# A change to a kernel

A Trainium2 kernel in raw Bass for eight cores. Each change is traced through the code before it is run; then its result is given, and at the end why.

## The inputs

From the reference program:

~~~python
kernel_name = 'mk_seq_postln_d1_jaxref_1024_2b0b7f'
~~~

The reference program's inputs, by name, type and shape, before any split over the cores:

~~~text
L0_attn_x: float32 [4, 4096, 1024]
L0_attn_W_in: float32 [1024, 3072]
L0_attn_b_in: float32 [3072]
L0_attn_k0: float32 [1, 1024, 128]
L0_attn_k1: float32 [1, 1024, 128]
L0_attn_gamma: float32 [1024]
L0_attn_beta: float32 [1024]
L0_attn_W_out: float32 [1024, 1024]
L0_attn_b_out: float32 [1024]
L0_ffn_norm1_w: float32 [1024]
L0_ffn_w1: float32 [4096, 1024]
L0_ffn_act_scale: float32 [1]
L0_ffn_act_bias: float32 [1]
L0_ffn_norm2_w: float32 [4096]
L0_ffn_w2: float32 [1024, 4096]
~~~

## The kernel

This version passes the check below. Parts that the changes do not touch are left out, as marked.

~~~python
import numpy as np
import ml_dtypes
import concourse.bass as bass
import concourse.mybir as mybir
from concourse.bass_utils import run_bass_kernel_spmd
F32 = mybir.dt.float32
BF16 = mybir.dt.bfloat16
F16 = mybir.dt.float16
F8 = mybir.dt.float8e4
OP = mybir.AluOpType
ACT = mybir.ActivationFunctionType
AX = mybir.AxisListType.X
BFnp = ml_dtypes.bfloat16
D = 1024
OPROJ = 3072
HID = 4096
KS = 128
TILE = 128
NHALO = 2
NT = 16
NALL = NHALO + NT
NWELEM = float(HID * D)
# ... lines 23 to 26 left out
    S = np.asarray(sgn, np.float64).copy()
    quarter = (P % 64 == 0)
    v0 = np.select([P == 0, P == 64, P == 128, P == 192], [0.0, 1.0, 0.0, -1.0])
    S = np.where(quarter, S * v0, S)
    P = np.where(quarter, 64, P)
    return P.astype(np.float32), S.astype(np.float32)
def _host_consts():
# ... lines 34 to 38 left out
        P, S = _phase_pair(phase, np.broadcast_to(np.asarray(sgn, np.float64),
                                                  P0.shape))
# ... lines 41 to 51 left out
    fr = np.arange(128)[:, None]
    j = np.arange(128, 256)[None, :]
    ph1 = fr * j + 64
    sg1 = np.where(fr == 0, 1.0 / N, 2.0 / N) * np.ones_like(j, dtype=np.float64)
    put("winv1", ph1, sg1)
    put("nwinv1", ph1, -sg1)
    ph2 = fr * j
# ... lines 59 to 62 left out
    kk = np.arange(KS)[:, None]
    put("mc", kk * f + 64, 1.0)
    phi = kk * f
# ... lines 66 to 68 left out
    phb = kk * f + 64
    phb[:, 0:1] = 128 * kk + 64
# ... lines 71 to 73 left out
    c["ones_sq"] = np.ones((128, 128), np.float32)
    return c
_CONST_SPECS = (("trig_p", [128, 1280], BF16), ("trig_s", [128, 1280], BF16),
                ("ones_sq", [128, 128], F32))
_ENGS = ("tensor", "vector", "scalar", "gpsimd", "sync")
_DMA_LANES = {"DS": 12, "DQ": 12}
_SEMS = (("T", "V", "S", "Q")
         + tuple(f"DS{i}" for i in range(_DMA_LANES["DS"]))
         + tuple(f"DQ{i}" for i in range(_DMA_LANES["DQ"])))
_INC = {"tensor": "T", "vector": "V", "scalar": "S", "gpsimd": "Q"}
class Sch:
# ... lines 85 to 89 left out
    def _flat(toks):
        out = []
        def rec(d):
            if not d:
                return
            if isinstance(d, tuple) and len(d) == 2 and isinstance(d[0], str):
                out.append(d)
# ... lines 97 to 99 left out
        rec(tuple(toks))
        return tuple(out)
    def op(self, eng, fn, after=(), inc=True):
        sem = _INC[eng] if inc else None
        if sem:
            self.cnt[sem] += 1
        self.ops[eng].append((fn, self._flat(after), sem, 1))
        return (sem, self.cnt[sem]) if sem else None
    def dma(self, eng, out, in_, after=(), **kw):
        q = "DQ" if eng == "gpsimd" else "DS"
        sem = f"{q}{self.lane[q]}"
        self.lane[q] = (self.lane[q] + 1) % _DMA_LANES[q]
        after = self._flat(after)
        if self.cnt[sem] > 0:
            after = after + ((sem, self.cnt[sem]),)
        self.cnt[sem] += 16
        self.ops[eng].append((lambda e: e.dma_start(out=out, in_=in_, **kw), after, sem, 16))
        return (sem, self.cnt[sem])
    def everything(self):
        return tuple((s, v) for s, v in self.cnt.items() if v > 0)
    def replay(self, eng_name, e, sems):
        waited = {}
        for fn, after, sem, by in self.ops[eng_name]:
            need = {}
            for s, v in after:
# ... lines 125 to 149 left out
def build_nc():
# ... lines 151 to 156 left out
    x_halo = din("x_halo", [NHALO * TILE, D])
    hm = din("hm", [128, NHALO])
    W_in = din("W_in", [D, OPROJ])
    b_in = din("b_in", [1, OPROJ])
# ... lines 161 to 163 left out
    W_out = din("W_out", [D, D])
    b_out = din("b_out", [1, D])
    nw1_r = din("nw1_r", [1, D])
    w1_t = din("w1_t", [D, HID])
    as_i = din("as_i", [1, 1])
    ab_i = din("ab_i", [1, 1])
    nw2_r = din("nw2_r", [1, HID])
    w2_t = din("w2_t", [HID, D])
# ... lines 172 to 177 left out
    ones_sq = A("ones_sq", [128, 128], F32)
    trig = A("trig", [128, 7 * 128], BF16)
    hm_s = A("hm_s", [128, NHALO], F32)
# ... lines 181 to 184 left out
    ln = {p: A("ln" + p, [128, 5 * NALL], F32) for p in "12"}
    xp_t = [A("xp0", [128, D], BF16)]
    stat = A("stat", [128, 8 * NT], F32)
    ch = A("ch", [128, 8 * 2 * NT], F32)
    mv3 = A("mv3", [128, 5 * NT], F32)
# ... lines 190 to 192 left out
    stg = [A(f"stg{i}", [128, 1024], F32) for i in range(3)]
    stg7 = A("stg7", [128, 1024], F32)
    o_wq1 = ar.cur
    wq1 = A("wq1", [128, 8 * HID], F8)
# ... lines 197 to 200 left out
    Wo = A("Wo", [128, 8 * D], BF16)
    o_K = ar.cur
    Ktab = [[A(f"K{k}{n}", [128, D], BF16) for n in "CIB"] for k in range(2)]
# ... lines 204 to 207 left out
    xr = [A(f"xr{i}", [128, D], F32) for i in range(4)]
    o_xn = ar.cur
    xn = [A(f"xn{i}", [128, D], BF16) for i in range(2)]
# ... lines 211 to 221 left out
    xpo = A("xpo", [128, D], BF16)
# ... lines 223 to 225 left out
    stg += [A(f"stg{i}", [128, 1024], F32) for i in range(3, 7)] + [stg7]
# ... lines 227 to 231 left out
    gamma_s = A("gamma_s", [128, 8], F32)
    beta_s = A("beta_s", [128, 8], F32)
    assert ar.cur <= o_x2 + D * 2
    ar.cur = o_free
    wq2b = A("wq2b", [128, 16 * D], F8)
    ar.cur = o_free + 8 * D
    t1 = [A("t1_0", [128, D], F32)]
    sqj = [A("sqj0", [128, D], BF16)]
    q16 = [A("q16_0", [128, D], F16)]
    assert ar.cur == o_free + 8 * D * 2
    t1.append(A("t1_1", [128, D], F32))
    sqj.append(A("sqj1", [128, D], BF16))
    q16 += [A(f"q16_{i}", [128, D], F16) for i in (1, 2)]
    xp_t += [A(f"xp{i}", [128, D], BF16) for i in (1, 2)]
    xq2o = [A("xq2o0", [128, D], BF16)]
    assert ar.cur == o_free + 16 * D * 2
    nw2r = A("nw2r", [128, HID], BF16)
    xq2o.append(A("xq2o1", [128, D], BF16))
    xq1T1 = A("xq1T1", [128, D], BF16)
    assert ar.cur <= o_free + 24 * D * 2
    ar.cur = o_K
    t2f = {2: A("t2f2", [128, D], F32)}
    ar.cur = o_K + 3 * D * 2
    t2f[3] = A("t2f3", [128, D], F32)
    ar.cur = o_beff
    t2f[0], t2f[1] = (A(f"t2f{i}", [128, D], F32) for i in range(2))
    ar.cur = o_xr + 2 * D * 4
    r1s = [A(f"r1s{i}", [128, D], F32) for i in range(2)]
    ar.cur = o_xn
    xq1 = A("xq1", [128, D], BF16)
    xq1T = [A("xq1T0", [128, D], BF16), xq1T1]
    nw1r = A("nw1r", [128, D], BF16)
    ar.cur = o_v
    xq2T = [A(f"xq2T{i}", [128, D], BF16) for i in range(4)]
    assert ar.cur == o_y1
    out_t = A("outb", [128, D], F32)
    sch = Sch()
    op, dma = sch.op, sch.dma
    from contextlib import ExitStack
    ctx = ExitStack()
    ps = [ctx.enter_context(nc.psum_tensor(f"ps{i}", [128, 1024], F32)) for i in range(4)]
    sems = {s: ctx.enter_context(nc.semaphore("sem_" + s)) for s in _SEMS}
    free = {}
    F = free.get
    turn = [0, 1, 2, 3]
    def rot():
        i = turn.pop(0)
        turn.append(i)
        return i, F(f"ps{i}")
    def half(i, h):
        return ps[i][:, h * 512:(h + 1) * 512]
    def act(out, in_, func, after=(), **kw):
        return op("scalar", lambda e: e.activation(out, in_, func, **kw), after)
    def tt(out, a, b, o, after=()):
        return op("vector", lambda e: e.tensor_tensor(out, a, b, o), after)
    def ts(out, a, s1, s2, o0, o1=None, after=()):
        if o1 is None:
            return op("vector", lambda e: e.tensor_scalar(out, a, s1, None, o0), after)
        return op("vector", lambda e: e.tensor_scalar(out, a, s1, s2, o0, o1), after)
    def stt(out, a, s, b, o0, o1, after=()):
        return op("vector", lambda e: e.scalar_tensor_tensor(out, a, s, b, o0, o1), after)
    def table(sid, after=()):
        op("scalar", lambda e: e.add_instruction(mybir.InstLoadActFuncSet(
# ... lines 295 to 308 stand in the diff
        tok_c = op("vector", (lambda i, val: lambda e: e.memset(cc[:, i:i + 1], val))(i, val))
    eps5, eps8, nmagic = (cc[:, i:i + 1] for i in range(3))
    def xsrc(j):
        return x_halo[j * TILE:(j + 1) * TILE, :] if j < NHALO else \
            x_own[(j - NHALO) * TILE:(j - NHALO + 1) * TILE, :]
    tok_x, tok_ln1, tok_xn, tok_xnT, tok_xadd = {}, {}, {}, {}, {}
    tok_v, tok_x1, tok_x2, tok_y1, tok_y2, tok_y2T = {}, {}, {}, {}, {}, {}
    tok_r, tok_ln2, tok_st, out_ps = {}, {}, {}, {}
    def xload(j):
        tok_x[j] = dma("sync", xr[j % 4][:], xsrc(j), (F(f"xr{j % 4}"),))
    tok_tp = dma("sync", tg[0][:], dram["c_trig_p"])
    tok_ts = dma("sync", tg[1][:], dram["c_trig_s"])
    tok_bt = dma("sync", beta_s[:], beta_t)
    tok_gm = dma("sync", gamma_s[:], gamma_t)
    tok_kT = [dma("sync", stg[3 + k_][:], kT_d[k_]) for k_ in range(2)]
# ... lines 324 to 330 stand in the diff
        g, c = divmod(p, 8)
        tok_wst[p] = dma("gpsimd", wst[p % 8][:],
                         W_in[c * 128:(c + 1) * 128, g * D:(g + 1) * D], after)
    for p in range(8):
        wst_load(p)
    _tp = 2.0 * np.pi
    _chi = float(np.float32(_tp / 256.0))
    _clo = float(np.float32(_tp / 256.0 - np.float64(_chi)))
    _thi = float(np.float32(_tp))
    _tlo = float(np.float32(_tp - np.float64(_thi)))
    tok_trig = {}
    def trig_sin():
        tP, tA, tB, tC = (tg[i][:] for i in (0, 2, 3, 4))
        k = ts(tA, tP, _chi, None, OP.mult, after=(tok_tp,))
        k = stt(tB, tP, _clo, tA, OP.mult, OP.add, (k,))
# ... lines 346 to 354 stand in the diff
        tok_trig["f"] = tt(trig[:], tg[4][:, 0:896], tg[1][:, 0:896], OP.mult)
# ... lines 356 to 381 stand in the diff
                         (tok_xn[j], F(f"xnT{j % 3}")), transpose=True)
# ... lines 383 to 389 stand in the diff
            wst_load(p + 8, (tok_cast[p], tok_acc[p]))
    def cast(p):
        g, c = divmod(p, 8)
        tok_cast[p] = tok_wg[g] = act(
            Wg[g][:, c * D:(c + 1) * D], wst[p % 8][:], ACT.Identity,
            (tok_wst[p], tok_gm, F("tg") if g else None), scale=gamma_s[:, c:c + 1])
        refill(p)
# ... lines 397 to 427 stand in the diff
        i, fr = rot()
        mm = None
        for h in range(2):
# ... lines 431 to 437 stand in the diff
        i, fr = rot()
        mm = None
        for h in range(2):
            for c in range(8):
                mm = op("tensor", (lambda h, c: lambda e: e.matmul(
                    half(i, h), xnT[j % 3][:, c * 128:(c + 1) * 128],
                    Wg[g][:, c * D + h * 512:c * D + (h + 1) * 512],
                    start=(c == 0), stop=(c == 7)))(h, c),
                    (tok_xnT[j], tok_wg[g], fr) if h == 0 and c == 0 else (),
                    inc=(h == 1 and c == 7))
# ... lines 448 to 457 stand in the diff
        if j < NHALO:
            t = ts(dst[:], dst[:], hm_s[:, j:j + 1], None, OP.mult, after=(t, tok_hm))
        tok_v[j] = t
    def proj_gate(j, g):
        i, mm = project(j, g)
        dst = (x1_b, x2_b)[g - 1]
        t = tt(dst[:], ps[i][:], beff[g][:], OP.add, (mm, tok_beff[g], F(f"x{g}")))
        free[f"ps{i}"] = t
        (tok_x1, tok_x2)[g - 1][j] = t
        if j == NALL - 1:
            seam(g, mm, t)
    def conv_fwd(k_, prev, cur, tp, tc):
        banks = []
        for a, b in (("wf1a", "wf1b"), ("wf2a", "wf2b")):
            i, fr = rot()
            mm = None
            for h in range(2):
                s = slice(h * 512, (h + 1) * 512)
                op("tensor", (lambda a, i, h, s: lambda e: e.matmul(
                    half(i, h), wf[a], prev[:, s], start=True, stop=False))(a, i, h, s),
                    (fr, tp, tok_trig["f"]), inc=False)
                mm = op("tensor", (lambda b, i, h, s: lambda e: e.matmul(
                    half(i, h), wf[b], cur[:, s], start=False, stop=True))(b, i, h, s),
                    (tc,), inc=(h == 1))
            banks.append((i, mm))
        return banks
    def conv_prod(k_, banks):
        toks = []
        for n, (re, tab) in enumerate(((0, 0), (0, 1), (1, 1), (1, 2))):
            i, mm = banks[re]
            toks.append(tt(Pb[n][:], ps[i][:], Ktab[k_][tab][:], OP.mult,
                           (mm, tok_K[k_], F(f"Pb{n}"))))
            free[f"ps{i}"] = toks[-1]
        free[f"K{k_}"] = toks[-1]
        return toks
    def conv_inv(toks):
        i, fr = rot()
        mm = None
        for n, w in enumerate(("winv1", "winv2", "nwinv1", "winv2")):
            for h in range(2):
                s = slice(h * 512, (h + 1) * 512)
                mm = op("tensor", (lambda n, w, h, s: lambda e: e.matmul(
                    half(i, h), wf[w], Pb[n][:, s], start=(n == 0), stop=(n == 3),
                    skip_group_check=True))(n, w, h, s),
                    (fr, toks[n]), inc=(n == 3 and h == 1))
        for n in range(4):
            free[f"Pb{n}"] = mm
        return i, mm
    def gate1(j, i, mm):
        tok_y1[j] = tt(y1[j % 2][:], ps[i][:], x1_b[:], OP.mult,
                       (mm, tok_x1[j], F(f"y1_{j % 2}")))
        free[f"ps{i}"] = tok_y1[j]
        free["x1"] = tok_y1[j]
    def gate2(j, i, mm):
        tok_y2[j] = tt(y2[:], ps[i][:], x2_b[:], OP.mult, (mm, tok_x2[j], F("y2")))
        free[f"ps{i}"] = tok_y2[j]
        free["x2"] = tok_y2[j]
        tok_y2T[j] = dma("sync", y2T[:].rearrange("p (j r) -> p j r", j=8), y2[:],
                         (tok_y2[j], F("y2T")), transpose=True)
        free["y2"] = tok_y2T[j]
    def project_out(j):
        i, fr = rot()
        mm = None
        for h in range(2):
            for c in range(8):
                mm = op("tensor", (lambda h, c: lambda e: e.matmul(
                    half(i, h), y2T[:, c * 128:(c + 1) * 128],
                    Wo[:, c * D + h * 512:c * D + (h + 1) * 512],
                    start=(c == 0), stop=(c == 7)))(h, c),
                    (tok_y2T[j], tok_wo, fr) if h == 0 and c == 0 else (),
                    inc=(h == 1 and c == 7))
        free["y2T"] = mm
        out_ps[j] = (i, mm)
    def residual(j):
        i, mm = out_ps[j]
        b = xr[j % 4]
        tok_r[j] = stt(b[:], b[:], 2.0, ps[i][:], OP.mult, OP.add, (mm, tok_xadd[j]))
        free[f"ps{i}"] = tok_r[j]
    def w_piece(w, n):
        if w == 0:
            c, dc = divmod(n, 8)
            return (w1_t[dc * 128:(dc + 1) * 128, c * 1024:(c + 1) * 1024],
                    wq1[:, dc * HID + c * 1024:dc * HID + (c + 1) * 1024])
        return (w2_t[n * 128:(n + 1) * 128, :],
                (wq2a, wq2b)[n // 16][:, (n % 16) * D:(n % 16 + 1) * D])
    jobs = [("sum", 0, n) for n in range(32)] + [("sum", 1, n) for n in range(8)]
    for n in range(24):
# ... lines 545 to 552 stand in the diff
    jnext = [None] * 128
    first = []
    seen = {}
    for k_, b_ in enumerate(jbuf):
        if b_ in seen:
            jnext[seen[b_]] = k_
        else:
            first.append(k_)
        seen[b_] = k_
    jload = [None] * 128
    tok_wsum = [[None] * 32, [None] * 32]
    tok_wqd = {}
    tok_scale = [None, None]
    njob = [0]
    def job_load(k_):
        kind, w, n = jobs[k_]
        b = jbuf[k_]
        jload[k_] = dma("gpsimd", stg[b][:], w_piece(w, n)[0], (F(f"stg{b}"),))
    tok_u = {}
    def whole(k_):
        kind, w, n = jobs[k_]
        if kind == "round" and k_ not in tok_u:
            assert tok_scale[w]
            b = stg[jbuf[k_]]
            tok_u[k_] = op("gpsimd", lambda e: e.tensor_scalar(
                b[:], b[:], wq[w][:, 1:2], MAGIC, OP.mult, OP.add), (jload[k_], tok_scale[w]))
    def work(count):
        for k_ in range(njob[0], min(128, njob[0] + count)):
            kind, w, n = jobs[k_]
            b = stg[jbuf[k_]]
            whole(k_)
            if k_ + 1 < 128:
                whole(k_ + 1)
            if kind == "sum":
                t = act(b[:], b[:], ACT.Abs, (jload[k_],), accum_out=wsum[w][:, n:n + 1])
                tok_wsum[w][n] = t
            else:
                dst = w_piece(w, n)[1]
                over = free["wst"] if w == 0 else F(f"stg{3 + n // 4}") if n < 16 else \
                    free["Wg0"] if n < 24 else free["q1_0"]
                t = act(dst, b[:], ACT.Sign, (tok_u[k_], tok_c, over), bias=nmagic,
                        saturate=False)
                tok_wqd[w, n] = t
            free[f"stg{jbuf[k_]}"] = t
            if jnext[k_] is not None:
                job_load(jnext[k_])
        njob[0] = min(128, njob[0] + count)
    def mean_a(w):
        free[f"tot{w}"] = op("vector", lambda e: e.reduce_sum(
            wq[w][:, 0:1], wsum[w][:], axis=AX), tuple(tok_wsum[w]))
    def mean_b(w):
        i, fr = rot()
        mm = op("tensor", lambda e: e.matmul(ps[i][:, 0:1], ones_sq[:], wq[w][:, 0:1],
                                             start=True, stop=True), (fr, free[f"tot{w}"]))
        t = ts(wq[w][:, 2:3], ps[i][:, 0:1], 1.0 / NWELEM, 1e-5, OP.mult, OP.max, (mm,))
        free[f"ps{i}"] = t
        tok_scale[w] = op("vector", lambda e: e.reciprocal(wq[w][:, 1:2], wq[w][:, 2:3]), (t,))
    def wdone(w):
        return tuple(tok_wqd[w, n] for n in range(32))
    def col(buf, n, t, i):
        return buf[:, n * t + i:n * t + i + 1]
    def round_to(dst, src, m_col, toks, h=None):
        if h is None:
            h = 1 + n16[0] % 2
            n16[0] += 1
        a = ts(q16[h][:], src, m_col, 1536.0, OP.mult, OP.add, (toks, F(f"q16_{h}")))
# ... lines 619 to 629 stand in the diff
        return {"m": m, "tm": tm, "k": kk, "tk": tk}
    tok_nw2 = []
    U, Dn = {}, {}
    n16 = [0]
# ... lines 634 to 657 stand in the diff
        for h in range(2):
            for dc in range(8):
                o = dc * HID + c * 1024 + h * 512
                mm = op("tensor", (lambda dc, h, o: lambda e: e.matmul(
                    half(i, h), xq1T[t % 2][:, dc * 128:(dc + 1) * 128], wq1[:, o:o + 512],
                    start=(dc == 0), stop=(dc == 7)))(dc, h, o),
                    (d["xT"], F(f"ps{i}"), wdone(0) if t == 0 and c == 0 else None)
                    if h == 0 and dc == 0 else (), inc=(h == 1 and dc == 7))
        if c == 3:
            free[f"xq1T{t % 2}"] = mm
        d[c] = (i, mm)
    def up_act(t, c):
        d = U[t]
        i, mm = d[c]
        r = r1s[c % 2]
        free[f"ps{i}"] = a = act(r[:], ps[i][:], ACT.Relu, (mm, d["tk"], F(f"r1s{c % 2}")),
                                 scale=d["k"])
        a = act(r[:], r[:], ACT.Square, (a,))
        a = act(t2f[c][:], r[:], ACT.Identity, (a, tok_as, tok_ab, F(f"t2f{c}")),
                scale=asab[:, 0:1], bias=asab[:, 1:2])
        a = act(sqj[1][:], t2f[c][:], ACT.Square, (a, F("sqj1")), accum_out=col(ss2, 4, t, c))
        free["sqj1"] = a
        d["a", c] = a
    def up_dve(t, c):
        a = U[t]["a", c]
        b = tt(t2f[c][:], t2f[c][:], nw2r[:, c * 1024:(c + 1) * 1024], OP.mult, (a, tok_nw2[0]))
        m = op("vector", lambda e: e.reduce_max(col(am2, 4, t, c), t2f[c][:], axis=AX,
                                                apply_absolute_value=True), (b,))
        e_ = Dn.setdefault(t, {"ss": [], "t": [], "am": [], "xT": []})
        e_["ss"].append(a)
        e_["t"].append(b)
        e_["am"].append(m)
    def up(t, c, i):
        up_mm(t, c, i)
        up_act(t, c)
        up_dve(t, c)
    def quant2(t):
        d = Dn[t]
        ss, am = col(stat, 8, t, 2), col(stat, 8, t, 3)
        a = op("vector", lambda e: e.reduce_sum(ss, ss2[:, 4 * t:4 * t + 4], axis=AX),
# ... lines 698 to 704 stand in the diff
        free[f"t2f{c}"], q = round_to((o, f"xq2o{c % 2}"), t2f[c][:], d["m"], (d["tm"], d["t"][c]))
        x = dma("sync", xq2T[c][:].rearrange("p (j r) -> p j r", j=8), o[:],
                (q, F(f"xq2T{c}")), transpose=True)
        free[f"xq2o{c % 2}"] = x
        d["xT"].append(x)
    def down(t, c):
        i = 2 + t % 2
        d = Dn[t]
        mm = None
        for h in range(2):
            for q in range(8):
                n = c * 8 + q
                o = (n % 16) * D + h * 512
                mm = op("tensor", (lambda q, n, h, o: lambda e: e.matmul(
                    half(i, h), xq2T[c][:, q * 128:(q + 1) * 128],
                    (wq2a, wq2b)[n // 16][:, o:o + 512], start=(c == 0 and q == 0),
                    stop=(c == 3 and q == 7), skip_group_check=True))(q, n, h, o),
                    (d["xT"][c], F(f"ps{i}") if c == 0 else None, wdone(1) if t == 0 else None)
                    if h == 0 and q == 0 else (), inc=(h == 1 and q == 7))
        free[f"xq2T{c}"] = mm
        d["mm"] = mm
    def add_stats(t):
        d = Dn[t]
        i = 2 + t % 2
        a = stt(out_t[:], ps[i][:], d["k"], xp_t[t % 3][:], OP.mult, OP.add,
                (d["mm"], d["tk"], F("outb")))
        free[f"ps{i}"] = a
        free[f"xp{t % 3}"] = a
        bs = bnst[:, 12 * (t % 2):12 * (t % 2) + 12]
# ... lines 734 to 745 stand in the diff
        for b in (("t1_1", "sqj1", "q16_1", "q16_2", "xp1", "xp2", "xq2o0") if g == 1 else
                  ("xq2o1", "xq1T1")):
            free[b] = mm
# ... lines 749 to 758 stand in the diff
        tok_st[j] = dma("sync", sc_xp[(j - NHALO) * TILE:(j - NHALO + 1) * TILE, :], xpo[:], (t,))
        free["xpo"] = tok_st[j]
    def first_fwd(i):
        f1 = conv_fwd(0, v_b[(i - 1) % 2], v_b[i % 2], tok_v[i - 1], tok_v[i])
        free[f"v{(i + 1) % 2}"] = free["v"] = f1[1][1]
        return conv_prod(0, f1)
    def first_inv(i, p1):
        gate1(i, *conv_inv(p1))
    def bias_out(j):
        tok_xadd[j] = op("gpsimd", lambda e: e.tensor_tensor(
# ... lines 769 to 814 stand in the diff
        if i + 1 < NALL:
            proj_v(i + 1)
        elif i == NALL - 1:
            free["r1s0"] = F("xr2")
# ... lines 819 to 839 stand in the diff
            up_dve(0, 2)
            up_dve(0, 3)
# ... lines 842 to 927 stand in the diff
        mean = None
# ... lines 929 to 944 stand in the diff
    for c in range(2):
        free[f"xq2T{c}"] = free["v"]
    free["xq2T2"], free["xq2T3"] = free["x1"], free["x2"]
    free["outb"] = (F("y1_0"), F("y1_1"))
    for s in range(1, NT + 2):
        t, p, o = s, s - 1, s - 2
        if 0 <= p < NT:
            quant2(p)
            for c in range(3):
                round2(p, c)
        if 0 <= o < NT:
            add_stats(o)
        if t + 1 < NT:
            xp_load(t + 1)
        if t < NT:
            up(t, 0, 0)
            up(t, 1, 1)
        if 0 <= o < NT:
            norm(o)
        if 0 <= p < NT:
            down(p, 0)
            round2(p, 3)
        if t + 1 < NT:
            quant1(t + 1)
        if t < NT:
            up(t, 2, 0)
        if 0 <= p < NT:
            down(p, 1)
        if t < NT:
            up(t, 3, 1)
        if 0 <= p < NT:
            down(p, 2)
            down(p, 3)
    final = sch.everything()
    with nc.Block() as block:
        @block.sync
        def _(e):
            sch.replay("sync", e, sems)
            for s, v in final:
                e.wait_ge(sems[s], v)
        @block.tensor
        def _(e):
            sch.replay("tensor", e, sems)
        @block.vector
        def _(e):
            sch.replay("vector", e, sems)
        @block.scalar
        def _(e):
            sch.replay("scalar", e, sems)
        @block.gpsimd
        def _(e):
            sch.replay("gpsimd", e, sems)
    ctx.close()
    return nc
def kernel(L0_attn_x, L0_attn_W_in, L0_attn_b_in, L0_attn_k0, L0_attn_k1,
           L0_attn_gamma, L0_attn_beta, L0_attn_W_out, L0_attn_b_out,
           L0_ffn_norm1_w, L0_ffn_w1, L0_ffn_act_scale, L0_ffn_act_bias,
           L0_ffn_norm2_w, L0_ffn_w2):
    x = np.ascontiguousarray(np.asarray(L0_attn_x, dtype=np.float32))
    B, T, _ = x.shape
    consts = _host_consts()
    nc = build_nc()
    shared = {
        "W_in": np.ascontiguousarray(np.asarray(L0_attn_W_in, np.float32)),
        "b_in": np.ascontiguousarray(np.asarray(L0_attn_b_in, np.float32)).reshape(1, OPROJ),
# ... lines 1010 to 1015 left out
        "W_out": np.ascontiguousarray(np.asarray(L0_attn_W_out, np.float32)),
# ... lines 1017 to 1021 left out
        "nw2_r": np.ascontiguousarray(np.asarray(L0_ffn_norm2_w, np.float32)).reshape(1, HID),
# ... lines 1023 to 1026 left out
    zeros_halo = np.zeros((NHALO * TILE, D), np.float32)
    hm0 = np.zeros((128, NHALO), np.float32)
    hm1 = np.ones((128, NHALO), np.float32)
    in_maps = []
    for core in range(8):
# ... lines 1032 to 1038 left out
        else:
            m["x_halo"] = np.ascontiguousarray(x[b, s - NHALO * TILE:s])
            m["hm"] = hm1
        in_maps.append(m)
    res = run_bass_kernel_spmd(nc, in_maps, core_ids=list(range(8)))
    out = np.empty((B, T, D), res.results[0]["out"].dtype)
    for core in range(8):
# ... lines 1046 to 1049 left out
~~~

## The check

Each version is built for the chip and then run in the instruction-level simulator with its race detector on. The run must end, and the outputs must be finite and agree with the reference within bounds. A version can fail by a data race, a semaphore race, a deadlock, NaN or inf, wrong values, a read of memory that it has not written, or a refusal by the build. The simulator fills memory that was never written with NaN and refuses most reads of bytes that still belong to an earlier tile. The race detector takes semaphore waits and drains, with what follows from them, as order. Queue order serves between TensorE's matmuls and transposes, except in the row-tile case below; on another engine it does not order a compute instruction's write after an earlier compute instruction's read, whatever the distance. It also counts as data races, when nothing orders them, two engines on one PSUM bank and 32-partition quadrant, reads included; two matmuls from different row tiles of one tiling mode into one bank and quadrant; and two Pool instructions in which different Q7 cores both read or both write the same 16 partitions, the cores being counted from each operand's start partition. A wait on an engine's compute instruction covers its earlier compute instructions. Most reads of SBUF or PSUM bytes last written under another tensor's name are refused, padding included.

## Change 1, to the kernel above

~~~diff
--- before.py
+++ after.py
@@ -295,14 +295,14 @@
             name=nc.get_next_instruction_name(), act_func_set_id=sid, ins=[], outs=[])),
            after, inc=False)
     from concourse.hw_specs import get_activation_tables
-    sin_set = sqrt_set = None
+    sin_set = log_set = None
     for _i, _funcs in enumerate(get_activation_tables(nc.m.arch).values()):
         fs = set(_funcs)
         if sin_set is None and ACT.Sin in fs:
             sin_set = _i
-        if sqrt_set is None and {ACT.Identity, ACT.Square, ACT.Relu, ACT.Abs, ACT.Sign,
-                                 ACT.Sqrt}.issubset(fs):
-            sqrt_set = _i
+        if log_set is None and {ACT.Identity, ACT.Square, ACT.Relu, ACT.Abs, ACT.Sign,
+                                ACT.Ln, ACT.Exp}.issubset(fs):
+            log_set = _i
     MAGIC = 12582912.0
     tok_c = None
     for i, val in enumerate((1e-5, 1e-8, -MAGIC)):
@@ -324,7 +324,11 @@
     xload(0)
     xload(1)
     tok_ones = dma("sync", ones_sq[:], dram["c_ones_sq"])
-    tok_bin = [dma("sync", stg[g][0:1, :], b_in[:, g * D:(g + 1) * D]) for g in range(3)]
+    acc = stg[5:8]
+    tok_bin = []
+    for g in range(3):
+        z = op("vector", (lambda g: lambda e: e.memset(acc[g][:], 0.0))(g))
+        tok_bin.append(dma("sync", acc[g][0:1, :], b_in[:, g * D:(g + 1) * D], (z,)))
     tok_hm = dma("sync", hm_s[:], hm)
     tok_wst = [None] * 24
     def wst_load(p, after=()):
@@ -346,9 +350,8 @@
         k = ts(tA, tP, 128.5, None, OP.is_gt, after=(k,))
         k = stt(tC, tA, -_thi, tB, OP.mult, OP.add, (k,))
         k = stt(tB, tA, -_tlo, tC, OP.mult, OP.add, (k,))
-        table(sin_set)
         tok_trig["s"] = act(tC, tB, ACT.Sin, (k,))
-        table(sqrt_set)
+        table(log_set)
     def trig_signs():
         k = tok_trig["s"]
         tok_trig["k"] = tt(trigk[:], tg[4][:, 896:1280], tg[1][:, 896:1280], OP.mult, (k, tok_ts))
@@ -356,26 +359,21 @@
         free["tg"] = tok_trig["f"]
     wf = {n: trig[:, i * 128:(i + 1) * 128] for i, n in enumerate(_TRIG_NAMES[:7])}
     km = [trigk[:, i * 128:(i + 1) * 128] for i in range(3)]
+    def rsqrt(tmp, dst, src, n, eps, after):
+        a = act(tmp, src, ACT.Ln, (after, tok_c), scale=1.0 / n, bias=eps)
+        return act(dst, tmp, ACT.Exp, (a,), scale=-0.5)
     def ln_stats(pre, j, buf, sink, after):
-        o = 5 * j
-        nmu, var, std, rs, nmr = (ln[pre][:, o + i:o + i + 1] for i in range(5))
-        a = act(sink[:], buf[:], ACT.Identity, after, scale=-1.0 / (32.0 * D), accum_out=nmu)
-        b = act(sink[:], buf[:], ACT.Square, (a,), scale=1.0 / 32.0, bias=nmu, accum_out=var)
-        return act(std, var, ACT.Sqrt, (b, tok_c), bias=eps5)
-    def ln_tiny(pre, j, tok):
-        o = 5 * j
-        nmu, var, std, rs, nmr = (ln[pre][:, o + i:o + i + 1] for i in range(5))
-        a = op("vector", lambda e: e.reciprocal(rs, std), (tok,))
-        return ts(nmr, nmu, rs, 32.0, OP.mult, OP.mult, (a,))
+        nmu, sq, lv, rs, nmr = (ln[pre][:, 5 * j + i:5 * j + i + 1] for i in range(5))
+        a = act(sink[:], buf[:], ACT.Identity, after, scale=-1.0 / D, accum_out=nmu)
+        b = act(sink[:], buf[:], ACT.Square, (a,), bias=nmu, accum_out=sq)
+        b = rsqrt(lv, rs, sq, D, eps5, b)
+        return act(nmr, nmu, ACT.Identity, (b,), scale=rs)
     def ln_norm(pre, j, buf, dst, tok):
-        o = 5 * j
-        rs, nmr = ln[pre][:, o + 3:o + 4], ln[pre][:, o + 4:o + 5]
+        rs, nmr = ln[pre][:, 5 * j + 3:5 * j + 4], ln[pre][:, 5 * j + 4:5 * j + 5]
         return act(dst[:], buf[:], ACT.Identity, (tok,), scale=rs, bias=nmr)
-    def ln1_stats(j):
+    def ln1(j):
         t = ln_stats("1", j, xr[j % 4], xn[j % 2], (tok_x[j], F(f"xn{j % 2}")))
-        tok_ln1[j] = ln_tiny("1", j, t)
-    def ln1_norm(j):
-        tok_xn[j] = ln_norm("1", j, xr[j % 4], xn[j % 2], tok_ln1[j])
+        tok_xn[j] = ln_norm("1", j, xr[j % 4], xn[j % 2], t)
         if j < NHALO:
             free[f"xr{j % 4}"] = tok_xn[j]
         tok_xnT[j] = dma("sync", xnT[j % 3][:].rearrange("p (j r) -> p j r", j=8), xn[j % 2][:],
@@ -383,7 +381,6 @@
         free[f"xn{j % 2}"] = tok_xnT[j]
     tok_wg = [None] * 3
     tok_beff = [None] * 3
-    acc = (stg[5], stg[6], stg[5])
     tok_cast, tok_acc = [None] * 24, [None] * 24
     def refill(p):
         if p + 8 < 24 and tok_cast[p] and tok_acc[p]:
@@ -397,31 +394,21 @@
     def beta_sum(p):
         g, c = divmod(p, 8)
         w = wst[p % 8]
-        if c == 0:
-            tok_acc[p] = ts(acc[g][:], w[:], beta_s[:, 0:1], None, OP.mult,
-                            after=(tok_wst[p], tok_bt, F(f"acc{g}")))
-        else:
-            tok_acc[p] = stt(acc[g][:], w[:], beta_s[:, c:c + 1], acc[g][:], OP.mult, OP.add,
-                             (tok_wst[p], tok_acc[p - 1]))
+        tok_acc[p] = stt(acc[g][:], w[:], beta_s[:, c:c + 1], acc[g][:], OP.mult, OP.add,
+                         (tok_wst[p], tok_acc[p - 1] if c else (tok_bt, tok_bin[g])))
         refill(p)
     def bias(g):
         i, fr = rot()
         mm = None
         for h in range(2):
-            op("tensor", (lambda h: lambda e: e.matmul(
-                half(i, h), ones_sq[:], acc[g][:, h * 512:(h + 1) * 512], start=True, stop=False,
-                skip_group_check=True))(h), (fr, tok_acc[8 * g + 7], tok_ones), inc=False)
             mm = op("tensor", (lambda h: lambda e: e.matmul(
-                half(i, h), ones_sq[0:1, :], stg[g][0:1, h * 512:(h + 1) * 512],
-                start=False, stop=True, skip_group_check=True))(h), (tok_bin[g],), inc=(h == 1))
+                half(i, h), ones_sq[:], acc[g][:, h * 512:(h + 1) * 512], start=True,
+                stop=True))(h), (fr, tok_acc[8 * g + 7], tok_ones), inc=(h == 1))
         tok_beff[g] = act(beff[g][:], ps[i][:], ACT.Identity, (mm,))
         free[f"ps{i}"] = tok_beff[g]
-        free[f"stg{g}"] = mm
-        if g == 0:
-            free["acc2"] = mm
+        free[f"stg{5 + g}"] = mm
         if g == 2:
             free["wst"] = (tok_cast[23], tok_acc[23])
-            free["stg5"] = free["stg6"] = mm
             free["x2"] = (tok_K[0], tok_K[1], tok_cast[23], tok_acc[23])
     tok_K = [None, None]
     def filter_part(k_, n):
@@ -431,7 +418,7 @@
             mm = op("tensor", (lambda h: lambda e: e.matmul(
                 half(i, h), km[n], stg[3 + k_][:, h * 512:(h + 1) * 512],
                 start=True, stop=True))(h), (fr, tok_trig["k"], tok_kT[k_]), inc=(h == 1))
-        tok_K[k_] = act(Ktab[k_][n][:], ps[i][:], ACT.Identity, (mm,))
+        tok_K[k_] = op("vector", lambda e: e.tensor_copy(Ktab[k_][n][:], ps[i][:]), (mm,))
         free[f"ps{i}"] = tok_K[k_]
         free[f"stg{3 + k_}"] = mm
     def project(j, g):
@@ -448,10 +435,15 @@
         if g == (2 if j >= 2 else j):
             free[f"xnT{j % 3}"] = mm
         return i, mm
-    def proj_v(j):
-        i, mm = project(j, 0)
+    v_ps = {}
+    def proj_v(j, out=True):
+        v_ps[j] = project(j, 0)
         if j == NALL - 1:
-            free["Wg0"] = mm
+            free["Wg0"] = v_ps[j][1]
+        if out:
+            proj_v_out(j)
+    def proj_v_out(j):
+        i, mm = v_ps[j]
         dst = v_b[j % 2]
         t = tt(dst[:], ps[i][:], beff[0][:], OP.add, (mm, tok_beff[0], F(f"v{j % 2}")))
         free[f"ps{i}"] = t
@@ -545,8 +537,7 @@
         jobs += [("round", 0, n), ("sum", 1, 8 + n)]
     jobs += [("round", 0, n) for n in range(24, 32)]
     jobs += [("round", 1, n) for n in range(32)]
-    ring = (6, 0, 1, 2, 5)
-    jbuf = [ring[k % 5] for k in range(96)]
+    jbuf = [k % 8 for k in range(96)]
     for n in range(32):
         may = [0, 1, 2, 7] + [b for b in (4, 5, 6) if n < 4 * (b - 3)]
         jbuf.append(min(may, key=lambda b: max([-1] + [k for k, x in enumerate(jbuf) if x == b])))
@@ -619,11 +610,9 @@
         free[f"q16_{h}"] = b = ts(dst[0][:], q16[h][:], -1536.0, None, OP.add,
                                   after=(a, F(dst[1])))
         return a, b
-    def scale_chain(t, pre, ss, amax, n, w, ss_tok, amax_tok):
-        std, rs, c, ic, m, kk = (col(ch, 8, 2 * t + pre, i) for i in range(6))
-        a = act(std, ss, ACT.Sqrt, (ss_tok, tok_c), scale=1.0 / n, bias=eps8)
-        a = op("vector", lambda e: e.reciprocal(rs, std), (a,))
-        cts = ts(c, amax, rs, 1e-5, OP.mult, OP.max, (a, amax_tok))
+    def scales(t, pre, amax, w, rs_tok, amax_tok):
+        lv, rs, c, ic, m, kk = (col(ch, 8, 2 * t + pre, i) for i in range(6))
+        cts = ts(c, amax, rs, 1e-5, OP.mult, OP.max, (rs_tok, amax_tok))
         a = op("vector", lambda e: e.reciprocal(ic, c), (cts,))
         tm = ts(m, ic, rs, 127.0, OP.mult, OP.mult, (a,))
         tk = ts(kk, c, wq[w][:, 2:3], 1.0 / 127.0, OP.mult, OP.mult)
@@ -634,24 +623,31 @@
     def xp_load(t):
         U[t] = {"ld": dma("sync", xp_t[t % 3][:], sc_xp[t * TILE:(t + 1) * TILE, :],
                           (F(f"xp{t % 3}"), tok_st[t + NHALO]))}
-    def quant1(t):
+    def quant1_act(t):
         d = U[t]
         k = min(t, 1)
-        xp = xp_t[t % 3]
-        ss, am = col(stat, 8, t, 0), col(stat, 8, t, 1)
-        a = act(sqj[k][:], xp[:], ACT.Square, (d["ld"], F(f"sqj{k}")), accum_out=ss)
-        free[f"sqj{k}"] = a
-        b = tt(t1[k][:], xp[:], nw1r[:], OP.mult, (d["ld"], tok_nw1[0], F(f"t1_{k}")))
+        ss = col(stat, 8, t, 0)
+        d["sq"] = free[f"sqj{k}"] = act(sqj[k][:], xp_t[t % 3][:], ACT.Square,
+                                        (d["ld"], F(f"sqj{k}")), accum_out=ss)
+        d["rs"] = rsqrt(col(ch, 8, 2 * t, 0), col(ch, 8, 2 * t, 1), ss, D, eps8, d["sq"])
+    def quant1_dve(t):
+        d = U[t]
+        k = min(t, 1)
+        am = col(stat, 8, t, 1)
+        b = tt(t1[k][:], xp_t[t % 3][:], nw1r[:], OP.mult, (d["ld"], tok_nw1[0], F(f"t1_{k}")))
         c = op("vector", lambda e: e.reduce_max(am, t1[k][:], axis=AX,
                                                 apply_absolute_value=True), (b,))
-        d.update(scale_chain(t, 0, ss, am, D, 0, a, c))
+        d.update(scales(t, 0, am, 0, d["rs"], c))
         free[f"t1_{k}"], q = round_to((xq1, "xq1"), t1[k][:], d["m"], (d["tm"], b),
                                       0 if t == 0 else None)
         if t == 0:
-            free["q1_0"] = (a, q)
+            free["q1_0"] = (d["sq"], q)
         d["xT"] = dma("sync", xq1T[t % 2][:].rearrange("p (j r) -> p j r", j=8), xq1[:],
                       (q, F(f"xq1T{t % 2}")), transpose=True)
         free["xq1"] = d["xT"]
+    def quant1(t):
+        quant1_act(t)
+        quant1_dve(t)
     def up_mm(t, c, i):
         d = U[t]
         mm = None
@@ -698,7 +694,8 @@
                tuple(d["ss"]))
         b = op("vector", lambda e: e.reduce_max(am, am2[:, 4 * t:4 * t + 4], axis=AX),
                tuple(d["am"]))
-        d.update(scale_chain(t, 1, ss, am, HID, 1, a, b))
+        a = rsqrt(col(ch, 8, 2 * t + 1, 0), col(ch, 8, 2 * t + 1, 1), ss, HID, eps8, a)
+        d.update(scales(t, 1, am, 1, a, b))
     def round2(t, c):
         d = Dn[t]
         o = xq2o[c % 2]
@@ -734,12 +731,13 @@
         for h in range(2):
             b = op("vector", (lambda h: lambda e: e.bn_stats(
                 bs[:, h * 6:(h + 1) * 6], out_t[:, h * 512:(h + 1) * 512]))(h), (a,))
-        d["mv"] = op("vector", lambda e: e.bn_aggr(mv3[:, 5 * t:5 * t + 2], bs), (b,))
+        b = op("vector", lambda e: e.bn_aggr(mv3[:, 5 * t:5 * t + 2], bs), (b,))
+        d["mv"] = ts(mv3[:, 5 * t:5 * t + 1], mv3[:, 5 * t:5 * t + 1], -1.0, None, OP.mult,
+                     after=(b,))
     def norm(t):
-        mu, var, std, rs, nmr = (col(mv3, 5, t, i) for i in range(5))
-        a = act(std, var, ACT.Sqrt, (Dn[t]["mv"], tok_c), bias=eps5)
-        a = op("vector", lambda e: e.reciprocal(rs, std), (a,))
-        a = stt(nmr, mu, -1.0, rs, OP.mult, OP.mult, (a,))
+        nmu, var, lv, rs, nmr = (col(mv3, 5, t, i) for i in range(5))
+        a = rsqrt(lv, rs, var, 1, eps5, Dn[t]["mv"])
+        a = act(nmr, nmu, ACT.Identity, (a,), scale=rs)
         a = act(out_t[:], out_t[:], ACT.Identity, (a,), bias=nmr, scale=rs)
         free["outb"] = dma("sync", out_d[t * TILE:(t + 1) * TILE, :], out_t[:], (a,))
     def seam(g, mm, t):
@@ -749,10 +747,9 @@
         if g == 2:
             tok_nw2.append(dma("gpsimd", nw2r[:], nw2_r[0, :].partition_broadcast(128), (mm,)))
             free["t2f0"] = free["t2f1"] = (t, tok_xadd[NALL - 1])
-    def ln2_stats(j):
-        return ln_stats("2", j, xr[j % 4], xpo, (tok_r[j], F("xpo")))
-    def ln2_norm(j):
-        t = ln_norm("2", j, xr[j % 4], xpo, tok_ln2[j])
+    def ln2(j):
+        t = ln_stats("2", j, xr[j % 4], xpo, (tok_r[j], F("xpo")))
+        t = ln_norm("2", j, xr[j % 4], xpo, t)
         free[f"xr{j % 4}"] = t
         if j + 4 < NALL:
             xload(j + 4)
@@ -769,46 +766,51 @@
             xr[j % 4][:], xr[j % 4][:], bo[:], OP.add), (tok_xn[j], tok_boh))
     def step(i, w_a=0, w_b=0, mean=None):
         c2 = NHALO <= i - 1 < NALL
-        done = NHALO <= i - 2 < NALL
         c1 = i < NALL
         if c2:
             f2 = conv_fwd(1, y1[(i - 2) % 2], y1[(i - 1) % 2], tok_y1[i - 2], tok_y1[i - 1])
             free[f"y1_{i % 2}"] = f2[1][1]
-        if done:
+        if i < NALL and NHALO <= i - 2:
             residual(i - 2)
-        if i + 1 < NALL:
-            ln1_norm(i + 1)
-        if done:
-            s2 = ln2_stats(i - 2)
+        if mean is not None:
+            mean_a(mean)
         if c2:
             p2 = conv_prod(1, f2)
+        if i >= NALL and i - 2 < NALL:
+            if i == NALL:
+                up_dve(0, 0)
+            residual(i - 2)
         if c1:
             proj_gate(i, 1)
         if i == NALL - 2:
+            xp_load(0)
             tok_nw1.append(dma("gpsimd", nw1r[:], nw1_r[0, :].partition_broadcast(128),
                                (F("xnT0"),)))
         if i == NALL - 1:
             xp_load(1)
         if mean is not None:
-            mean_a(mean)
+            mean_b(mean)
         if i == NALL:
             up_mm(0, 1, rot()[0])
         if c2:
             gate2(i - 1, *conv_inv(p2))
-        if done:
-            tok_ln2[i - 2] = ln_tiny("2", i - 2, s2)
         if i == NALL:
+            quant1_dve(1)
             free["r1s1"] = F("xr3")
             free["t2f3"] = F("K1")
             up_act(0, 1)
             up_dve(0, 1)
             up_mm(0, 2, rot()[0])
             up_mm(0, 3, rot()[0])
-        work(w_a)
-        if done:
-            ln2_norm(i - 2)
+        if NHALO <= i - 2 < NALL:
+            ln2(i - 2)
         elif i == 3:
             xload(5)
+        if i == NALL - 1:
+            quant1_act(1)
+        work(w_a)
+        if i + 2 < NALL:
+            ln1(i + 2)
         if c1:
             proj_gate(i, 2)
             p1 = first_fwd(i)
@@ -819,21 +821,15 @@
             free["t2f2"] = F("K0")
             up_mm(0, 0, rot()[0])
             up_act(0, 0)
-        if mean is not None:
-            mean_b(mean)
+        if i == NALL - 2:
+            quant1_act(0)
         work(w_b)
         if c1:
             first_inv(i, p1)
-        if i + 2 < NALL:
-            ln1_stats(i + 2)
         if i + 1 < NALL:
             bias_out(i + 1)
         if i == NALL - 2:
-            xp_load(0)
-            quant1(0)
-        elif i == NALL - 1:
-            up_dve(0, 0)
-            quant1(1)
+            quant1_dve(0)
         elif i == NALL:
             up_act(0, 2)
             up_act(0, 3)
@@ -842,86 +838,74 @@
         if c2:
             project_out(i - 1)
     tok_nw1 = []
+    def both(*ps_):
+        for p in ps_:
+            cast(p)
+            beta_sum(p)
+    table(sin_set)
+    cast(0)
+    cast(1)
     trig_sin()
     beta_sum(0)
     beta_sum(1)
     trig_signs()
-    for p in range(3):
-        cast(p)
-    beta_sum(2)
     filter_part(0, 0)
-    cast(3)
-    beta_sum(3)
+    both(2)
     filter_part(0, 1)
-    ln1_stats(0)
+    ln1(0)
+    both(3)
     filter_part(0, 2)
-    ln1_norm(0)
-    cast(4)
-    beta_sum(4)
+    both(4)
     filter_part(1, 0)
-    ln1_stats(1)
+    ln1(1)
+    both(5)
     filter_part(1, 1)
-    cast(5)
-    beta_sum(5)
+    both(6)
     filter_part(1, 2)
-    ln1_norm(1)
+    both(7)
     xload(2)
     xload(3)
-    for p in (6, 7):
-        cast(p)
-        beta_sum(p)
+    proj_v(0, False)
+    proj_v(1, False)
     bias(0)
-    for p in (8, 9):
-        cast(p)
-        beta_sum(p)
-    proj_v(0)
-    cast(10)
-    beta_sum(10)
-    proj_v(1)
-    ln1_stats(2)
-    for p in (11, 12):
-        cast(p)
-        beta_sum(p)
-    ln1_norm(2)
+    both(8, 9)
+    proj_v_out(0)
+    proj_v_out(1)
+    both(10)
+    ln1(2)
+    both(11, 12)
     p1 = first_fwd(1)
     xload(4)
-    for p in (13, 14, 15):
-        cast(p)
-        beta_sum(p)
+    both(13, 14)
     proj_v(2)
+    both(15)
+    ln1(3)
     bias(1)
     proj_gate(1, 1)
-    ln1_stats(3)
+    both(16, 17)
     first_inv(1, p1)
-    for p in (16, 17):
-        cast(p)
-        beta_sum(p)
-    ln1_norm(3)
     proj_gate(2, 1)
-    for p in (18, 19):
-        cast(p)
-        beta_sum(p)
+    both(18, 19)
     p1 = first_fwd(2)
-    for p in (20, 21):
-        cast(p)
-        beta_sum(p)
+    both(20, 21)
     proj_v(3)
+    both(22, 23)
+    ln1(4)
     first_inv(2, p1)
-    for p in (22, 23):
-        cast(p)
-        beta_sum(p)
+    for k_ in first[:4]:
+        job_load(k_)
     tok_bo = dma("gpsimd", bo[:], b_out[0, :].partition_broadcast(128))
     tok_as = dma("sync", asab[:, 0:1], as_i[0, :].partition_broadcast(128))
     tok_ab = dma("sync", asab[:, 1:2], ab_i[0, :].partition_broadcast(128))
+    tok_wo = tuple(dma("gpsimd", Wo[:, c * D:(c + 1) * D], W_out[c * 128:(c + 1) * 128, :])
+                   for c in range(8))
     bias(2)
     proj_gate(2, 2)
-    ln1_stats(4)
-    tok_wo = tuple(dma("gpsimd", Wo[:, c * D:(c + 1) * D], W_out[c * 128:(c + 1) * 128, :])
-                   for c in range(8))
+    work(4)
     tok_boh = ts(bo[:], bo[:], 0.5, None, OP.mult, after=(tok_bo,))
     bias_out(2)
     bias_out(3)
-    for k_ in first:
+    for k_ in first[4:]:
         job_load(k_)
     done_sum = [False, False]
     for i in range(3, NALL + 2):
@@ -929,16 +913,14 @@
         for w, last in ((0, 31), (1, 87)):
             if njob[0] > last and not done_sum[w]:
                 mean, done_sum[w] = w, True
-        if i <= 10:
-            step(i, 3, 6, mean)
-        elif i <= 15:
-            step(i, 3, 5, mean)
+        if i <= 15:
+            step(i, *((6, 2) if mean is None else (3, 5)), mean)
         elif i == 16:
-            step(i, 0, 8, mean)
+            step(i, 4, 6, mean)
         elif i == 17:
-            step(i, 3, 3, mean)
+            step(i, 3, 4, mean)
         elif i == 18:
-            step(i, 2, 0, mean)
+            step(i, 3, 0, mean)
         else:
             step(i, 0, 0, mean)
     assert njob[0] == 128 and all(done_sum)
~~~

### Trace

1. The diff, in order.
 - Table choice: `sqrt_set` becomes `log_set` (Ln and Exp in place of Sqrt).
 - `acc = stg[5:8]`, zeroed by Vector. `b_in` goes by DMA into row 0.
 - `table(sin_set)` moves to the prologue.
 - `rsqrt` is done with Ln and Exp on ScalarE. `ln_stats`, `ln1`, `ln2` and `norm` stay on ScalarE.
 - `beta_sum`/`bias`: one accumulate form, one matmul per half.
 - `filter_part` evacuates on Vector.
 - `proj_v` is split from `proj_v_out`.
 - `jbuf` uses 8 staging buffers for jobs 0..95.
 - `scale_chain` becomes `scales`. `quant1` splits into `quant1_act` and `quant1_dve`.
 - `add_stats` negates the mean.
 - `step`: order of ln, work, mean and quant1 changes.
 - Prologue reordered; work counts changed.

2. Is the new bias sum right? The memset yields `z`, the DMA of row 0 waits on `(z,)`, and `beta_sum` at c=0 waits on `(tok_bt, tok_bin[g])`. Column sums through `ones_sq` then include `b_in` once. Each half is one group in its own bank, `start=True, stop=True`. `free[f"stg{5 + g}"] = mm` releases the buffer. Closed.

3. Does the log form give the right statistics? `scale=-1.0 / D` with the accumulator gives -mean. Square with bias nmu sums (x-mean)^2, and Ln with `scale=1.0 / n, bias=eps` then Exp at -0.5 gives the reciprocal root. `nmr` = nmu*rs. In `norm`, n=1 and the mean is negated beforehand by `d["mv"]`. Each small result is waited on by token. The table set holds both Ln and Exp, as the Trainium skill on ScalarE lists `natural_log_exp_and_others`. Closed.

4. PSUM rotation in the prologue: `proj_v(0, False)`, `proj_v(1, False)`, `bias(0)` take three of four pairs before `proj_v_out` frees two. The next use of either comes after its free entry is set. `filter_part` sets its free entry to the Vector token, so the next matmul waits for that. Closed.

5. Staging ring. `first` is jobs 0..7 on stg0..7. Jobs 0..3 load before `bias(2)`; stg3 has its filter matmul as free token. Jobs 4..7 load after `bias(2)`, so stg5..7 have theirs. Job 8 reloads stg0 after job 0's Abs. Tail: last uses are 88..95, so n=0,1,2 take 0,1,2 and n=3 takes stg4 (job 99). n=4 (job 100) writes `wq2a` over stg4 and waits on `F("stg4")`, job 99's token. n=10 takes stg6 (job 106) before n=12 writes over stg6. Closed.

6. Work counts: 4, then 13 steps of 8 for i=3..15, giving 108. Step 16 adds 10 (118), step 17 adds 7 (125), step 18 adds 3 (128). The first mean runs at i=7 (njob 36), before job 40 needs `tok_scale[0]`. The second runs at i=14 (njob 92), before job 96. Step 16's `work(4)` covers n=12..15 and `work(6)` n=16..21, needing `free["Wg0"]`, set by `proj_v(17)` in between. Job 120 (n=24) needs `free["q1_0"]`, set at the end of step 16. The counts hold.

7. x loads: `ln2(i-2)` issues `xload(i+2)` just before `ln1(i + 2)` in the same step, and i=3 issues `xload(5)`. The token exists in time. Closed.

8. The new place of `quant1_act(0)`. In step 16 the printed order is `proj_gate(16, 2)`, `first_fwd(16)`, `proj_v(17)`, then `if i == NALL - 2: quant1_act(0)`, then `work(w_b)`. It writes `sqj[0]` by ScalarE. Which bytes are those? `ar.cur = o_free + 8 * D`, t1_0 takes 4096 bytes, sqj0 the next 2048: offsets 12288 to 14335 from `o_free`. The assert puts q16_0's end at `o_free + 8 * D * 2`, 16384, which is exactly one `Wg` tensor in bf16. `wq2b` starts at `o_free`, and its pieces n=16..23 wait on `free["Wg0"]`. `seam` releases the 16 to 32 KiB names for g=1 and the later ones for g=2. So these bytes are Wg0; its allocation line is left out, but the guards and asserts fit only that layout.

9. Does anything make ScalarE wait for the last reader of Wg0? That reader is `project(17, 0)`, with `free["Wg0"] = v_ps[j][1]`. The Square waits on `(d["ld"], F("sqj0"))`. No printed line sets `free["sqj0"]` earlier; `seam` names only `sqj1`. `d["ld"]` is `xp_load(0)`, waiting on `tok_st[2]` and `F("xp0")`, both far older than `proj_v(17)`.

10. Do ScalarE's earlier instructions carry the wait? In step 16 it runs `ln2(14)` (on `tok_r[14]`, an early residual) and `work(4)`, whose n=12..15 wait on Pool tokens, loads and `F("stg6")`. `ln1(18)` does not exist. None follows the matmuls of `proj_v(17)`, the latest TensorE work so far. Before the change, `quant1(0)` stood after `work(8)`, whose n=16 Sign had already made ScalarE wait on `free["Wg0"]`. That wait now comes after the Square.

11. Does the same hole exist for Vector? `quant1_dve(0)` writes t1_0 and q16_0 at the end of step 16, after Vector has executed the `proj_v_out(17)` add waiting on `mm`. That side is closed. `quant1_act(1)` writes sqj1, whose free entry is the last `seam(1)` matmul. It is closed too. Only sqj0 is open.

12. Consequence: TensorE reads Wg0, including bytes 12288..14335 (chunk c=6), with no order against ScalarE's write of sqj0. The Trainium skill's overview says engines run in parallel and meet only through semaphores. If the Square lands first, the matmul would also read bytes last written as sqj0, a refused read; the missing order exists on every schedule.

13. Forecast: the other changed areas close, and the unordered ScalarE write of sqj0 over Wg0 while `proj_v(17)` may still read should be reported as a data race, with a foreign-tile read as the lesser possibility.

Verdict before the run: it fails with a data race (chance of passing: 8 in 100).

### Result

The version failed with a data race.

~~~text
RaceCondition: Single-core race (core 0)
WRITE(sqj0_125) without proper synchronization with prior op READ(Wg0_67) which is PE instruction #1475, but this WRITE is only synchronized with PE instructions through #1412.
Prior Instruction I-2118 :  PE Matmult out=[dt.float32@ps1_set:[[1024, 128], [1, 512]]] in=[dt.bfloat16@Wg0_67_set+6144:[[8192, 128], [1, 512]], dt.bfloat16@xnT2_89_set+768:[[1024, 128], [1, 128]]] start_tensor_calc=False stop_tensor_calc=False tile_size=(128, 128) tile_position=(0, 0) 
Current Instruction I-5767 : ACT Activation wait:S[sem_DS2]>=112 out=[dt.bfloat16@sqj0_125_set:[[1024, 128], [1, 1024]], dt.float32@stat_55_set:[[128, 128], [1, 1]]] in=[dt.bfloat16@xp0_54_set:[[1024, 128], [1, 1024]], 0, 1, 0] func=ActivationFunctionType.Square  update:S[sem_S]++1
~~~

## Trying a fix

Steps 8 to 10 found this: the Square writing sqj0 waits only for DS2 and is synchronized with PE only through #1412, while Matmult #1475 reads Wg0 from element 6144, byte 12288. A repair must give F("sqj0") proj_v(17)'s token; sqj1, t1_0 and q16_0 are already ordered.

~~~diff
--- before.py
+++ after.py
@@ -440,5 +440,5 @@
         v_ps[j] = project(j, 0)
         if j == NALL - 1:
-            free["Wg0"] = v_ps[j][1]
+            free["Wg0"] = free["sqj0"] = v_ps[j][1]
         if out:
             proj_v_out(j)
~~~

proj_v(17) is recorded before quant1_act(0), so the Square now waits for the last Wg0 matmul. No deadlock should follow: those matmuls need ln1(17) from step 15 and earlier PSUM releases, and work(w_b) already makes ScalarE wait there. No count or space changes. The remaining risk is a second fault among the reordered loads, tables and staging buffers that this race hid. Chance of passing: 88 in 100.

The patched version passed the check.

The pass confirms that this race is gone and that no second fault showed under the check; the patched version was not run on a chip. It cures the fault, with the token of the last `Wg0` read. It gives up an overlap of the Square with `proj_v(17)`'s matmuls. The "must" of the try is too strong: placing `quant1_act(0)` after `work(w_b)` should order it too, since that call's first Sign waits on `free["Wg0"]`. That version was not run.

## Why change 1 failed

The deciding rule is the check's: a write must be ordered after another engine's read, by semaphore waits or drains and what follows from them. In the original kernel `quant1(0)` followed `work(8)`, jobs 112 to 119, and the n=16 Sign there had already made ScalarE wait. The Trainium skill's overview says engines run in parallel and meet only through semaphores, so a chip could overwrite weights still being read. How often it would is not known.

The trace in hindsight. Steps 8 to 10 decided it, and step 12 named the same pair: sqj0 against chunk c=6 of Wg0.

One slip, in step 9: "`tok_st[2]` and `F("xp0")`, both far older than `proj_v(17)`". Only `tok_st[2]` is a token. No printed line sets `free["xp0"]` before `add_stats(0)`, so that entry is empty. The finding is unaffected.

The recounts hold: 4 + 104 = 108, then 118, 125 and 128; means at njob 36 and 92; n=3 on stg4 and n=10 on stg6.

Step 8 inferred Wg0's place from asserts because its allocation is left out; the +6144 in the message confirms it. The pass of the patched version settles, for the simulator and these inputs, the doubts closed in steps 2 to 7 and all of step 11. That includes the Vector part, since t1_0 and q16_0 got no guard and rest on the `proj_v_out(17)` add's wait on `mm`. Step 12's foreign-tile read was not reported, and the added wait excludes it.

To carry over. When a write into reused memory is moved earlier on its engine, list the instructions it now precedes and check whether one of them carried the wait for the old buffer's last reader. An empty `free` entry for the new name gives no wait of its own.
